# A change to a kernel

A Trainium2 kernel in raw Bass. Each change is traced through the code before it is run; then its result is given, and at the end why.

## The inputs

The reference program's inputs, by name, type and shape:

~~~text
L0_attn_x: float32 [16, 512, 128]
L0_attn_Wq: float32 [128, 128]
L0_attn_bq: float32 [128]
L0_attn_Wk: float32 [128, 128]
L0_attn_bk: float32 [128]
L0_attn_Wv: float32 [128, 128]
L0_attn_bv: float32 [128]
L0_attn_Wo: float32 [128, 128]
L0_attn_bo: float32 [128]
L0_ffn_gate_w: float32 [8, 128]
L0_ffn_w1: float32 [8, 512, 128]
L0_ffn_w2: float32 [8, 128, 512]
L0_ffn_w3: float32 [8, 512, 128]
~~~

## The kernel

This version passes the check below. Parts that the changes do not touch are left out, as marked.

~~~python
from contextlib import ExitStack
import numpy as np
import concourse.bass as bass
from concourse import mybir
P = 128
NB, L, D = 16, 512, 128
NH = 16
DK = D // NH
NT = NB * L
QC = L // P
HG = 4
NG = NH // HG
VW = 32
PARTS = 3
KR = PARTS * PARTS * DK
KPLANES = 2 * PARTS
MB = 3
MR = 2
E, F = 8, 512
FC = F // P
HALVES = 2
TK = HALVES * P
REGION = NT + TK
FULL = 2 * NT // TK - (E - 1)
TILES = FULL + (2 * NT - FULL * TK) // P + E - 1
ROUTED = NB - 3
FIRST = 2 * ROUTED * L // TK - (E - 1)
ROW = 132
SKIP = 1 << 20
IDLE = 24
EPS = 1e-5
JITTER2 = 0.02
SCALE = float(1.0 / np.sqrt(np.float32(DK)))
BIG = 3.0e38
def layer(nc, xT, x, wqT, wkT, wvT, woT, bq, bk, bv, bo, gateT, w1T, w3T, w2T, out):
    f32, bf16, i32 = mybir.dt.float32, mybir.dt.bfloat16, mybir.dt.int32
    ALU, ACT, AXX = mybir.AluOpType, mybir.ActivationFunctionType, mybir.AxisListType.X
    q_parts_d = nc.dram_tensor("q_parts_d", [2, PARTS, DK, NH * L], bf16).ap()
    k_parts_d = nc.dram_tensor("k_parts_d", [2, KPLANES, DK, NH * L], bf16).ap()
    y_d = nc.dram_tensor("y_d", [2 * NT, D], f32).ap()
    rows_d = nc.dram_tensor("rows_d", [E * REGION + E * TK, ROW], f32).ap()
# ... lines 42 to 45 left out
    with ctx:
        def sb(name, shape, dt=f32):
            return ctx.enter_context(nc.sbuf_tensor(name + "_sb", shape, dt))
        def sem(name):
            return ctx.enter_context(nc.semaphore(name))
        regions = [sb(f"region{n}", [P, E * F]) for n in range(4)]
        QS = [regions[n][:, :].bitcast(bf16).rearrange("p (h q) -> p h q", h=NH) for n in (0, 1)]
        KS = [regions[n][:, :].bitcast(bf16).rearrange("p (h q) -> p h q", h=NH) for n in (2, 3)]
        W1, W3, W2 = regions[0], regions[2], regions[1]
        pt_flat = [sb(f"probs{n}", [P, HG * QC * L]) for n in range(2)]
        PT = [t[:, :].rearrange("p (j c q) -> p j c q", j=HG, c=QC) for t in pt_flat]
# ... lines 57 to 68 left out
        upper = sb("upper", [P, P])
        ones = sb("ones", [P, P])
        maxima_sb = [sb(f"{n}_maxima", [P, MB, L], bf16) for n in "qk"]
        QM, KM = ([t[:, n, :] for n in range(MB)] for t in maxima_sb)
        full = [sb(f"full_{n}", [P, L]) for n in "qk"]
        qk_parts = [sb(f"{n}_parts", [P, PARTS, L], bf16) for n in "qk"]
        VE = [sb(f"values{n}", [P, QC, NH, VW]) for n in range(2)]
# ... lines 76 to 80 left out
        TN = sb("TN", [P, NG, L // VW, VW])
# ... lines 82 to 90 left out
        LL = sb("logits", [P, 2, QC, E])
# ... lines 92 to 96 left out
        H = sb("H", [P, 2, QC, E])
# ... lines 98 to 109 left out
        XE = [sb(f"sent{n}", [P, QC, 2, ROW]) for n in range(2)]
# ... lines 111 to 119 left out
        def table(words):
            first = table_at[0]
            table_at[0] += words
            return table_words[:, first:table_at[0]]
# ... lines 124 to 128 left out
        def psum(name, banks):
            return ctx.enter_context(nc.psum_tensor(name, [P, banks, L], f32))
        mx_ps = psum("mx_ps", HG)
        ring_ps = [psum(f"ring_ps{n}", 1) for n in range(3)]
        acc_ps = psum("acc_ps", 1)
        def carve(n, at, words):
            return pt_flat[n][:, at:at + words]
        RING, YRING = 6, 3
        values_flat = VE[0][:, :, :, :].rearrange("p c h v -> p (c h v)")
        XG = [values_flat[:, n * HALVES * ROW:(n + 1) * HALVES * ROW].rearrange("p (w r) -> p w r", w=HALVES)
              for n in range(RING)]
        parts_flat = [t[:, :, :].rearrange("p t q -> p (t q)").bitcast(f32) for t in qk_parts]
        XGT = [parts_flat[1][:, n * TK:(n + 1) * TK] for n in range(2)]
        XB = [QM[0].bitcast(f32), QM[1].bitcast(f32),
              values_flat[:, RING * HALVES * ROW:RING * HALVES * ROW + TK], parts_flat[1][:, 2 * TK:3 * TK]]
        BRING = len(XB)
        at = 0
        SG = [carve(0, at + n * FC * TK, FC * TK).rearrange("p (c q) -> p c q", c=FC) for n in range(2)]
        at += 2 * FC * TK
        HH = [carve(0, at + n * FC * TK, FC * TK).rearrange("p (c q) -> p c q", c=FC) for n in range(2)]
        at += 2 * FC * TK
        YO = [carve(0, at + n * TK, TK).rearrange("p (w d) -> p w d", w=HALVES) for n in range(YRING)]
# ... lines 151 to 153 left out
        def tile_by_expert(first, last):
            words = (last - first) * E
            return [parts_flat[0][0:1, n * words:(n + 1) * words].rearrange("p (t e) -> p t e", e=E) for n in range(2)]
        FRING, RRING = 6, 4
        def carve3(n):
            return carve(1, n * L, L).rearrange("p (c d) -> p c d", c=QC)
        Y0, Y1 = ([carve3(FRING * k + n) for n in range(FRING)] for k in range(2))
        RES = [carve3(2 * FRING + n) for n in range(RRING)]
# ... lines 162 to 189 left out
        s_xg = [sem(f"xg_loaded{n}") for n in range(RING)]
        s_xb_in = [sem(f"row_blocks_loaded{n}") for n in range(BRING)]
        s_turned, s_xgt_ready, s_xgt = sem("rows_turned"), sem("xgt_ready"), sem("xgt_drained")
        s_up, s_lin, s_silu, s_h = sem("up_ready"), sem("lin_ready"), sem("silu_done"), sem("h_done")
# ... lines 194 to 201 left out
        UNITS, STEPS = NB * NG, 2 * QC
        PERIODS = range(-3 * NG, NB * NG)
        def is_unit(u):
            return 0 <= u < UNITS
        def is_seq(b):
            return 0 <= b < NB
        BEHIND = {(0, 3): ("k1", 2), (1, 3): ("v0", 1), (1, 5): ("v1", 1), (1, 7): ("px", -2),
                  (2, 5): ("wo0", -1), (2, 7): ("wo1", -1), (3, 3): ("q0", 3), (3, 5): ("q1", 3), (3, 7): ("k0", 3)}
        ONCE = {(-2 * NG, 4): ("gc", 0), (-2 * NG + 1, 0): ("gw", 0)}
        ROUTE = {(0, 0): range(0, 3), (0, 2): range(3, 6), (0, 4): range(6, 9), (1, 0): range(9, 10), (1, 4): range(10, 13),
# ... lines 212 to 230 left out
        TAIL_RING = {(1, 1): ("px", NB - 2), (5, 0): ("wo0", NB - 1), (5, 1): ("wo1", NB - 1),
                     (15, 1): ("px", NB - 1)}
        TAIL = ring_count
# ... lines 234 to 236 left out
        def half(name):
            return slice(L // 2 * int(name[1]), L // 2 * (int(name[1]) + 1))
        def bank_of(n):
            return ring_ps[n % 3 if n < TAIL else 2][:, 0, :]
        def qk_loaded(u):
            return s_qk_loaded[u % (2 * NG)], UNIT_LOADS * (u // (2 * NG) + 1)
        def maxima_in(u):
            return s_maxima_in[u % MB], MAXIMA_LOADS * (u // MB + 1)
        def stored(b, which):
            return s_parts_stored[which], STORES[which] * (b + 1)
        def score_rows(t, g):
            return t[0:KR, HG * g:HG * (g + 1), :]
        def score_queries(b, g):
            return q_parts_d[b % 2, :, :, HG * g * L:HG * (g + 1) * L].rearrange("t d q -> (t d) q")\
                .unsqueeze(1).to_broadcast([PARTS * DK, PARTS, HG * L])
        def score_keys(b, g):
            first = k_parts_d[b % 2, 1:1 + PARTS, :, HG * g * L:HG * (g + 1) * L]
            return bass.AP(first.tensor, first.offset, [[NH * L, PARTS * DK], [DK * NH * L, PARTS], [1, HG * L]])
        def maxima_rows(t, u, j):
            return t[u % MB][VW * j:VW * (j + 1), :]
        def maxima_queries(u, j):
            b, h = u // NG, HG * (u % NG) + j
            return q_parts_d[b % 2, 0:2, :, h * L:(h + 1) * L].rearrange("t d q -> (t d) q")\
                .unsqueeze(1).to_broadcast([2 * DK, 2, L])
        def maxima_keys(u, j):
            b, h = u // NG, HG * (u % NG) + j
            first = k_parts_d[b % 2, 0:2, :, h * L:(h + 1) * L]
            return bass.AP(first.tensor, first.offset, [[NH * L, 2 * DK], [DK * NH * L, 2], [1, L]])
        def split_no(b, which):
            return 2 * b + which - (b > 0)
        def split_done(b, which):
            return (s_k0_split, 1) if (b, which) == (0, 1) else (s_split, split_no(b, which) + 1)
        def halves(t):
            return HALVES if t < FULL else 1
        def rows_in(t):
            return s_xg[t % RING], 16 * (t // RING + 1)
        def blocks_in(t):
            return s_xb_in[t % BRING], 16 * (P // VW) * (t // BRING + 1)
        def rows_out(t):
            return s_y_out[t % YRING], 16 * sum(halves(n) for n in range(t % YRING, t + 1, YRING))
        def is_tile(t):
            return 0 <= t < TILES
        SPARE, SENT = 16, 16 * 2 * QC
        NORM, LN, RT, SENT_STEPS, OFFS = 8, 2 * QC, 20, QC + 3, QC + 1
        block = ctx.enter_context(nc.Block())
        @block.sync
        def _(sp):
            def load_xT(b):
                if is_seq(b - 2):
                    sp.wait_ge(s_ring_ready, ring_at["v1", b - 2] + 1)
                sp.dma_start(xT_sb[b % 2][:, :], xT[:, b * L:(b + 1) * L]).then_inc(s_xT[b % 2], 16)
            load_xT(0)
            for dst, src in ((wq_sb, wqT), (wk_sb, wkT)):
                sp.dma_start(dst[:, :], src).then_inc(s_weights_qk, 16)
            for dst, src in ((wvg_sb[:, 0:D], wvT), (gate_sb[:, :], gateT)):
                sp.dma_start(dst, src).then_inc(s_weights, 16)
            for j in range(HG):
                sp.dma_start(wo_sb[VW * j:VW * (j + 1), :],
                             woT.rearrange("(g j d) n -> j g d n", j=HG, d=DK)[j]).then_inc(s_weights, 16)
            sp.dma_start(bv_sb[:, :], bv.to_broadcast([P, D])).then_inc(s_weights, 16)
            sp.dma_start(bo_sb[:, :], bo.to_broadcast([P, D])).then_inc(s_weights, 16)
            def load_x(b):
                if is_seq(b - 1):
                    sp.wait_ge(s_ysum, b)
                sp.dma_start(x_sb[:, :, :], x_b[b]).then_inc(s_x, 16)
            def store_parts(b, which):
                sp.wait_ge(*split_done(b, which))
                if is_seq(b - 2):
                    for g in range(NG):
                        sp.wait_ge(*qk_loaded(NG * (b - 2) + g))
                def by_head(planes):
                    return planes.rearrange("t d (h q) -> (d h) t q", q=L)
                if which == 0:
                    sp.dma_start(by_head(q_parts_d[b % 2]), qk_parts[0][:, :, :]).then_inc(s_parts_stored[0], 16)
                else:
                    for n, (i, j) in enumerate(((0, 1), (0, 2), (1, 0))):
                        parts = qk_parts[1][:, i:j + 1:j - i, :] if i < j else qk_parts[1][:, i::-1, :]
                        sp.dma_start(by_head(k_parts_d[b % 2, 2 * n:2 * n + 2]), parts).then_inc(s_parts_stored[1], 16)
            def load_maxima(u):
                b, g = divmod(u, NG)
                if g == 0:
                    for which in range(2):
                        sp.wait_ge(*stored(b, which))
                if u >= MB:
                    sp.wait_ge(s_mx_ready, QC * (u - MB + 1))
                s_loaded = maxima_in(u)[0]
                for j in range(HG):
                    if u >= MB:
                        sp.dma_start(maxima_rows(QM, u, j), maxima_queries(u, j)).then_inc(s_loaded, 16)
                    sp.dma_start(maxima_rows(KM, u, j), maxima_keys(u, j)).then_inc(s_loaded, 16)
            def load_qk(u):
                b, g = divmod(u, NG)
                if g == 0:
                    for which in range(2):
                        sp.wait_ge(*stored(b, which))
                if is_unit(u - 2 * NG):
                    sp.wait_ge(s_ring_ready, ring_at["st", u - 2 * NG, 15] + 1)
                else:
                    sp.wait_ge(s_ones, b % 2 + 1)
                s_loaded = qk_loaded(u)[0]
                if b > 0:
                    sp.dma_start(score_rows(QS[b % 2], g), score_queries(b, g)).then_inc(s_loaded, 16)
                sp.dma_start(score_rows(KS[b % 2], g), score_keys(b, g)).then_inc(s_loaded, 16)
            def move_negmax(u):
                b, g = divmod(u, NG)
                sp.wait_ge(s_m_split, u + 1)
                for t in range(MR):
                    sp.dma_start(QS[b % 2][KR + t:KR + t + 1, HG * g:HG * (g + 1), :]
                                 .rearrange("o h (c q) -> o (h c) q", c=QC),
                                 negmax_parts[u % 2][:, t, :]).then_inc(s_m_loaded[u % 2], 16)
            def load_weights(u, s_loaded, *weights):
                sp.wait_ge(s_ring_ready, ring_at["st", u, 15] + 1)
                words = slice(E * F // NG * (u % NG), E * F // NG * (u % NG + 1))
                for dst, src in weights:
                    sp.dma_start(dst[:, words], src[:, words]).then_inc(s_loaded, 16)
            for p in PERIODS:
                b, g = divmod(p, NG)
                if is_unit(p + 1):
                    move_negmax(p + 1)
                if g == 1 and is_seq(b - 1):
                    load_x(b - 1)
                if g == 1:
                    if is_seq(b + 2):
                        store_parts(b + 2, 0)
                    if b + 2 == 0:
                        store_parts(0, 1)
                if g == 2 and 2 < b + 3 < NB:
                    load_xT(b + 3)
                if g == 3 and 0 < b + 2 < NB:
                    store_parts(b + 2, 1)
                if (b, g) in ((-2, 2), (-1, 0)):
                    load_xT(b + 3)
                if 0 <= p + 6 < MB:
                    load_maxima(p + 6)
                if is_unit(p + 5):
                    load_qk(p + 5)
                if p + 4 >= MB and is_unit(p + 4):
                    load_maxima(p + 4)
                if UNITS - 2 * NG < p <= UNITS - NG:
                    load_weights(p - 1, s_w13, (W1, w1T), (W3, w3T))
                elif p > UNITS - NG:
                    load_weights(p - 1, s_w2, (W2, w2T))
            def pad_end(e):
                sp.wait_ge(s_ends, 1)
                end = sp.value_load(end_i[0:1, e:e + 1], min_val=0, max_val=E * REGION - TK)
                sp.dma_start(rows_d[bass.ds(end, P), :], padrow[:, :]).then_inc(s_pad, 16)
            load_x(NB - 1)
            sp.wait_ge(s_scattered, SPARE + SENT * ROUTED)
            sp.wait_ge(s_tab_done, 1)
            sp.wait_ge(s_pv_ready, UNITS - NG)
            sp.wait_ge(s_mx_ready, QC * UNITS)
            def first_row(t):
                return sp.value_load(row0_i[0:1, t:t + 1], min_val=0, max_val=E * REGION + (E - 1) * TK)
            def load_blocks(t):
                if t >= BRING:
                    sp.wait_ge(s_turned, t - BRING + 1)
                elif t == BRING - 1:
                    sp.wait_ge(*stored(NB - 1, 1))
                row = first_row(t)
                for i in range(P // VW):
                    sp.dma_start(XB[t % BRING][VW * i:VW * (i + 1), :].rearrange("s (j r) -> s j r", r=VW),
                                 rows_d[bass.ds(row, TK), VW * i:VW * (i + 1)].rearrange("(j s) r -> s j r", s=VW))\
                      .then_inc(s_xb_in[t % BRING], 16)
            def load_rows(t):
                if t >= RING:
                    sp.wait_ge(*rows_out(t - RING))
                row = first_row(t)
                sp.dma_start(XG[t % RING][:, 0:halves(t), :], rows_d[bass.ds(row, P * halves(t)), :]
                             .rearrange("(w p) r -> p w r", p=P)).then_inc(s_xg[t % RING], 16)
            for t in range(TILES):
                if t == BRING:
                    load_weights(UNITS - 1, s_w2, (W2, w2T))
                elif RING + 21 <= t < RING + 21 + E:
                    pad_end(t - RING - 21)
                elif t == FIRST:
                    sp.wait_ge(s_scattered, SPARE + SENT * NB)
                    sp.wait_ge(s_pad, 16 * E)
                    sp.wait_ge(s_tab_done, 3)
                if t < FULL:
                    load_blocks(t)
                for n in range(t - 2 if t <= FULL else t, t - 1 if t < FULL else t + 1):
                    if is_tile(n):
                        load_rows(n)
            for t in range(TILES - YRING, TILES):
                sp.wait_ge(*rows_out(t))
            sp.wait_ge(s_pv_ready, UNITS)
            def final_load(b):
                if b >= FRING:
                    sp.wait_ge(s_f_sum, b - FRING + 1)
                for s, rows in enumerate((Y0, Y1)):
                    sp.dma_start(rows[b % FRING], y_f[s, b]).then_inc(s_f_in[b % FRING], 16)
            def final_store(b):
                sp.wait_ge(s_f_norm, b + 1)
                sp.dma_start(out_f[b], RES[b % RRING]).then_inc(s_f_stored[b % RRING], 16)
            for b in range(FRING):
                final_load(b)
            for b in range(NB + 3):
                if b + FRING < NB:
                    final_load(b + FRING)
                if b >= 3:
                    final_store(b - 3)
            for b in range(NB - RRING, NB):
                sp.wait_ge(s_f_stored[b % RRING], 16 * (b // RRING + 1))
        @block.tensor
        def _(pe):
            def ring_bank(*what):
                n = ring_at[what]
                if n >= 3:
                    pe.wait_ge(s_ring_done, n - 2 if n < TAIL else n)
                return bank_of(n)
            def maxima(u, c):
                n = QC * u + c
                if n >= 1:
                    pe.wait_ge(s_mx_done, n)
                if c == 0:
                    pe.wait_ge(*maxima_in(u))
                q, k = QM[u % MB], KM[u % MB]
                for j in range(HG):
                    rows = slice(VW * j, VW * (j + 1))
                    last = nc.tensor.matmul(mx_ps[:, j, :], q[rows, P * c:P * (c + 1)], k[rows, :], start=True, stop=True)
                last.then_inc(s_mx_ready, 1)
            def scores(u, i):
                b, g = divmod(u, NG)
                h, c = HG * g + i // QC, i % QC
                bank = ring_bank("st", u, i)
                if i == 0:
                    pe.wait_ge(*qk_loaded(u))
                    pe.wait_ge(s_m_loaded[u % 2], 16 * MR * (u // 2 + 1))
                nc.tensor.matmul(bank, KS[b % 2][0:KR + MR, h, P * c:P * (c + 1)],
                                 QS[b % 2][0:KR + MR, h, :], start=True, stop=True).then_inc(s_ring_ready, 1)
            def values(u, c):
                b, g = divmod(u, NG)
                if c == 0:
                    if u > 0:
                        pe.wait_ge(s_acc_drained, u)
                    pe.wait_ge(s_v_step, 3 * (b + 1))
                pe.wait_ge(s_ring_done, ring_at["st", u, (HG - 1) * QC + c] + 1)
                for j in range(HG):
                    last = nc.tensor.matmul(acc_ps[VW * j:VW * (j + 1), 0, :], VE[b % 2][:, c, HG * g + j, :],
                                            PT[u % 2][:, j, c, :], start=(c == 0), stop=(c == QC - 1))
                if c == QC - 1:
                    last.then_inc(s_pv_ready, 1)
            def negmax_to_rows(u):
                bank = ring_bank("mT", u)
                pe.wait_ge(s_mx_done, QC * (u + 1))
                nc.tensor.transpose(bank[0:HG * QC, 0:P], rowmax[u % 2][:, :], ident[:, :])\
                  .then_inc(s_ring_ready, 1)
            def behind(name, b):
                bank = ring_bank(name, b)
                if name in ("q0", "q1", "k0", "k1"):
                    if name == "q0":
                        pe.wait_ge(s_xT[b % 2], 16 * (b // 2 + 1))
                    last = nc.tensor.matmul(bank[:, 0:L // 2], (wq_sb if name[0] == "q" else wk_sb)[:, :],
                                            xT_sb[b % 2][:, half(name)], start=True, stop=True)
                elif name == "gc":
                    pe.wait_ge(s_weights, s_weights_last)
                    pe.wait_ge(s_const, 1)
                    pe.wait_ge(s_woh, 1)
                    nc.tensor.matmul(bank[:, 0:E], centre[:, :], gate_sb[:, :], start=True, stop=True)
                    nc.tensor.transpose(bank[:, P:2 * P], wog_sb[:, 0:D], ident[:, :])
                    last = nc.tensor.transpose(bank[:, 2 * P:3 * P], bo_sb[:, :], ident[:, :])
                elif name == "gw":
                    pe.wait_ge(s_ring_done, ring_at["gc", b] + 1)
                    for n in range(2):
                        last = nc.tensor.matmul(bank[:, E * n:E * (n + 1)], ysum[:, n, :], wvg_sb[:, D:D + E],
                                                start=True, stop=True)
                elif name in ("v0", "v1"):
                    for i in range(QC // 2):
                        c = QC // 2 * int(name[1:]) + i
                        last = nc.tensor.matmul(bank[:, (D + E) * i:(D + E) * (i + 1)], xT_sb[b % 2][:, P * c:P * (c + 1)],
                                                wvg_sb[:, :], start=True, stop=True)
                elif name in ("wo0", "wo1"):
                    pe.wait_ge(s_at, b + 1)
                    if b == 0:
                        pe.wait_ge(s_ring_done, ring_at["gw", 0] + 1)
                    for i in range(QC // 2):
                        c = QC // 2 * int(name[2:]) + i
                        last = nc.tensor.matmul(bank[:, (D + E) * i:(D + E) * (i + 1)], attnT[:, P * c:P * (c + 1)],
                                                wog_sb[:, :], start=True, stop=True)
                elif name == "px":
                    pe.wait_ge(s_rt, RT * b + 12)
                    nc.tensor.matmul(bank[:, 0:QC * E], upper[:, :], Hs[:, :, :], start=True, stop=True)
                    last = nc.tensor.matmul(bank[:, QC * E:2 * QC * E], ones[:, :], Hs[:, :, :],
                                            start=True, stop=True)
                last.then_inc(s_ring_ready, 1)
            pe.wait_ge(s_weights_qk, s_weights_qk_last)
            for p in PERIODS:
                b, g = divmod(p, NG)
                for k in range(STEPS):
                    c = k // 2
                    if k % 2 == 0 and is_unit(p + 2):
                        maxima(p + 2, c)
                        if p + 2 in (0, 1):
                            for n in range(8):
                                nc.tensor.matmul(acc_ps[:, 0, :], QM[p + 2][:, 0:P], KM[p + 2][:, :], start=True, stop=True)
                    if is_unit(p):
                        scores(p, 2 * k)
                    if k % 2 == 1 and is_unit(p - 1):
                        values(p - 1, c)
                    if is_unit(p):
                        scores(p, 2 * k + 1)
                    if k == 1 and is_unit(p + 1):
                        negmax_to_rows(p + 1)
                    if (p, k) in ONCE:
                        behind(*ONCE[p, k])
                    if (g, k) in BEHIND:
                        name, off = BEHIND[g, k]
                        if is_seq(b + off):
                            behind(name, b + off)
            def small_tile_in(t):
                pe.wait_ge(*rows_in(t))
                for w in range(halves(t)):
                    last = nc.tensor.transpose(xgt_ps[:, TK * (t % 2) + P * w:TK * (t % 2) + P * (w + 1)],
                                               XG[t % RING][:, w, 0:P], ident[:, :])
                last.then_inc(s_xgt_ready, 1)
            def tile_up(t):
                if t < FULL:
                    pe.wait_ge(s_turned, t + 1)
                else:
                    pe.wait_ge(s_xgt, t - FULL + 1)
                pe.wait_ge(s_w_copied, 2 * t + 1)
                if t >= 1:
                    pe.wait_ge(s_silu, t)
                for c in range(FC):
                    n = P * halves(t)
                    last = nc.tensor.matmul(up_ps[:, c, 0:n], W1T[t % 2][:, P * c:P * (c + 1)], XGT[t % 2][:, 0:n],
                                            start=True, stop=True)
                last.then_inc(s_up, 1)
            def tile_lin(t):
                pe.wait_ge(s_w_copied, 2 * t + 2)
                if t >= 1:
                    pe.wait_ge(s_h, t)
                for c in range(FC):
                    n = P * halves(t)
                    last = nc.tensor.matmul(lin_ps[:, c, 0:n], W3T[t % 2][:, P * c:P * (c + 1)], XGT[t % 2][:, 0:n],
                                            start=True, stop=True)
                last.then_inc(s_lin, 1)
            def tile_down(t):
                if t == 0:
                    pe.wait_ge(s_tab_done, 1)
                    pe.wait_ge(s_ring_done, TAIL)
                if t == FIRST:
                    pe.wait_ge(s_tab_done, 3)
                expert = pe.value_load(woff_i[0:1, t:t + 1], min_val=0, max_val=(E - 1) * F)
                if t == 0:
                    pe.wait_ge(s_w2, 16 * NG)
                pe.wait_ge(s_h, t + 1)
                if t >= 2:
                    pe.wait_ge(s_y, t - 1)
                for w in range(halves(t)):
                    at = TK * (t % 2) + D * w
                    for c in range(FC):
                        last = nc.tensor.matmul(y_ps[:, at:at + D], HH[t % 2][:, c, P * w:P * (w + 1)],
                                                W2[:, bass.ds(expert + c * D, D)], start=(c == 0), stop=(c == FC - 1))
                last.then_inc(s_y_ready, 1)
            def beside(t, place):
                if t == 0:
                    for c in (0, 1) if place == 0 else (2, 3):
                        values(UNITS - 1, c)
                if (t, place) in TAIL_RING:
                    behind(*TAIL_RING[t, place])
            pe.wait_ge(s_mx_done, QC * UNITS)
            for t in range(TILES + 1):
                if is_tile(t):
                    tile_up(t)
                beside(t, 0)
                if FULL <= t + 1 < TILES:
                    small_tile_in(t + 1)
                if is_tile(t - 1):
                    tile_down(t - 1)
                if is_tile(t):
                    tile_lin(t)
                beside(t, 1)
            for n in range(IDLE):
                nc.tensor.matmul(acc_ps[:, 0, :], KS[1][:, 0, 0:P], KS[1][:, 0, :], start=True, stop=True)
            for b in range(NB):
                pe.wait_ge(s_f_in[b % FRING], 16 * 2 * (b // FRING + 1))
                if b >= 4:
                    pe.wait_ge(s_f_norm, b - 3)
                for n, part in enumerate((Y0, Y1)):
                    last = nc.tensor.matmul(sum_ps[b % 4], ident[:, :], part[b % FRING].rearrange("p c d -> p (c d)"),
                                            start=(n == 0), stop=(n == 1))
                last.then_inc(s_f_sum, 1)
        @block.scalar
        def _(act):
            for dst, src in ((bq_sb, bq), (bk_sb, bk)):
                nc.scalar.dma_start(dst[:, :], src).then_inc(s_biases_qk, 16)
            act.wait_ge(s_pool_const, 1)
            nc.scalar.activation(warm[:, :], ones[:, 0:1], ACT.Identity).then_inc(s_warm, 1)
            act.wait_ge(s_biases_qk, 16 * 2)
            def ring_bank(*what):
                act.wait_ge(s_ring_ready, ring_at[what] + 1)
                return bank_of(ring_at[what])
            def exp_chunk(u, i):
                if i == 0 and u >= 2:
                    act.wait_ge(s_pv_ready, u - 1)
                nc.scalar.activation(PT[u % 2][:, i // QC, i % QC, :], ring_bank("st", u, i),
                                     ACT.Exp, scale=SCALE).then_inc(s_ring_done, 1)
            def negmax_rows(u):
                if u >= 2:
                    act.wait_ge(s_m_split, u - 1)
                nc.scalar.activation(negmax[u % 2][:, :], ring_bank("mT", u)[0:HG * QC, 0:P], ACT.Copy)\
                  .then_inc(s_ring_done, 1)
            def behind(name, b):
                if name == "gc":
                    act.wait_ge(s_weights, s_weights_last)
                    nc.scalar.activation(wog_sb[:, 0:D], wo_sb[:, :], ACT.Copy, scale=0.5).then_inc(s_woh, 1)
                bank = ring_bank(name, b)
                if name in ("q0", "q1", "k0", "k1"):
                    which = int(name[0] == "k")
                    if b > 0:
                        act.wait_ge(*split_done(b - 1, which))
                    done = nc.scalar.activation(full[which][:, half(name)], bank[:, 0:L // 2], ACT.Identity,
                                                bias=(bq_sb, bk_sb)[which][:, 0:1])
                elif name == "gc":
                    nc.scalar.activation(wvg_sb[:, D:D + E], bank[:, 0:E], ACT.Copy)
                    done = nc.scalar.activation(ysum[:, 0:2, :], bank[:, P:3 * P].rearrange("p (n d) -> p n d", n=2), ACT.Copy)
                elif name == "gw":
                    nc.scalar.activation(wog_sb[:, D:D + E], bank[:, 0:E], ACT.Copy)
                    done = nc.scalar.activation(bog_sb[:, :], bank[:, E:2 * E], ACT.Copy)
                elif name in ("v0", "v1"):
                    chunks = slice(QC // 2 * int(name[1:]), QC // 2 * (int(name[1:]) + 1))
                    if b == 0:
                        act.wait_ge(s_const_dve, 10)
                    if b >= 2:
# ... lines 662 to 679 left out
            def load_first_queries(u):
                act.wait_ge(*stored(0, 0))
                act.wait_ge(s_ones, 1)
                if u < MB:
                    for j in range(HG):
                        nc.scalar.dma_start(maxima_rows(QM, u, j), maxima_queries(u, j)).then_inc(maxima_in(u)[0], 16)
                nc.scalar.dma_start(score_rows(QS[0], u), score_queries(0, u)).then_inc(qk_loaded(u)[0], 16)
            def magnitudes(b):
                act.wait_ge(s_logits, b + 1)
                if b > 0:
                    act.wait_ge(s_rt, RT * b)
                nc.scalar.activation(mags[:, :, :], LL[:, 0, :, :], ACT.Abs).then_inc(s_mags, 1)
            def routing_exp(b):
                act.wait_ge(s_rt, RT * b + 8)
                nc.scalar.activation(expd[:, :, :, :], dist[:, :, :, :], ACT.Exp, scale=-1.0).then_inc(s_expd, 1)
            def normed_rows(b, c):
                if c == 0:
                    act.wait_ge(s_rstd, 4 * (b + 1))
                nc.scalar.activation(XE[b % 2][:, c, 0, 0:D], ysum[:, c, :], ACT.Identity, scale=rstd[:, c:c + 1],
                                     bias=shift[:, c:c + 1]).then_inc(s_sent_step, 1)
            def copy_weights(t):
                if t >= 2:
                    act.wait_ge(s_lin, t - 1)
                if t == FIRST:
                    act.wait_ge(s_tab_done, 3)
                expert = act.value_load(woff_i[0:1, t:t + 1], min_val=0, max_val=(E - 1) * F)
                for to, held in ((W1T, W1), (W3T, W3)):
                    nc.scalar.activation(to[t % 2], held[:, bass.ds(expert, F)], ACT.Copy, scale=2.0)\
                      .then_inc(s_w_copied, 1)
# ... lines 709 to 739 left out
            def small_tile_in(t):
                act.wait_ge(s_xgt_ready, t - FULL + 1)
                n = P * halves(t)
                nc.scalar.activation(XGT[t % 2][:, 0:n], xgt_ps[:, TK * (t % 2):TK * (t % 2) + n], ACT.Copy)\
                  .then_inc(s_xgt, 1)
# ... lines 745 to 776 left out
        def _(dve):
            V = nc.vector
            step_of = [0]
            def cst(ins):
                step_of[0] += 1
                ins.then_inc(s_const_dve, 1)
                dve.wait_ge(s_const_dve, step_of[0])
            two_ones = float(np.array([0x3F803F80], np.uint32).view(np.float32)[0])
            V.memset(regions[2][64:P, :], two_ones).then_inc(s_ones, 1)
            def clear(n):
                cst(V.memset(VE[n][:, :, :, :], 0.0))
                cst(V.memset(VE[n][:, :, :, 2 * DK], 1.0))
                cst(V.memset(VE[n][:, :, :, 2 * DK + 1], 1.0))
                cst(V.tensor_scalar(VE[n][:, 0, :, 2 * DK + 1], VE[n][:, 0, :, 2 * DK + 1], notkey0[:, 0:1],
                                    None, ALU.mult))
                cst(V.memset(XE[n][:, :, :, :], 0.0))
# ... lines 793 to 805 left out
            def maxima(u, c):
                n = QC * u + c
                if c == 0 and u >= 2:
                    dve.wait_ge(s_ring_ready, ring_at["mT", u - 2] + 1)
                dve.wait_ge(s_mx_ready, n + 1)
                V.tensor_reduce(rowmax[u % 2][:, :].rearrange("p (j c) -> p j c", c=QC)[:, :, c], mx_ps[:, :, :], axis=AXX,
                                op=ALU.max, negate=True).then_inc(s_mx_done, 1)
            def sums_by_query(u):
                b, g = divmod(u, NG)
                if g == 0 and b > 0:
                    dve.wait_ge(s_norm, NORM * (b - 1) + 7)
                dve.wait_ge(s_pv_ready, u + 1)
                V.transpose(TN[:, g, :, :].rearrange("p c v -> p (c v)"), acc_ps[:, 0, :]).then_inc(s_acc_drained, 1)
            SUMS = TN[:, :, :, :].rearrange("p g c v -> p (g c) v")
            def second_sums(b):
                dve.wait_ge(s_acc_drained, NG * (b + 1))
                dve.wait_ge(s_norm, NORM * b)
                V.scalar_tensor_tensor(out=recips[:, 1, :], in0=SUMS[:, :, 2 * DK], scalar=1e-9, in1=SUMS[:, :, 2 * DK + 1],
                                       op0=ALU.mult, op1=ALU.max).then_inc(s_norm, 1)
            def reciprocals(b):
                dve.wait_ge(s_norm, NORM * b + 2)
                V.reciprocal(recips[:, 0, :], recips[:, 0, :]).then_inc(s_norm, 1)
            def attn_to_rows(b):
                dve.wait_ge(s_norm, NORM * (b + 1))
                if b > 0:
                    dve.wait_ge(s_ring_ready, ring_at["wo1", b - 1] + 1)
                V.transpose(attnT[:, :], attn[:, :, :, :].rearrange("p c g d -> p (c g d)")).then_inc(s_at, 1)
            def ln_stats(b, chunks):
                dve.wait_ge(s_ysum, b + 1)
                for c in chunks:
                    V.bn_stats(stats[:, c, :], ysum[:, c, :]).then_inc(s_ln, 1)
            def ln_moments(b, chunks):
                if b > 0:
                    dve.wait_ge(s_rstd, 4 * b)
                for c in chunks:
                    dve.wait_ge(s_ln, LN * b + c + QC)
                    V.bn_aggr(meanvar[:, c, :], stats[:, c, :]).then_inc(s_ln, 1)
            H1, H2 = H[:, 0, :, :], H[:, 1, :, :]
            L1, L2 = LL[:, 0, :, :], LL[:, 1, :, :]
            def per_chunk(x):
                return x.unsqueeze(2).to_broadcast([P, QC, E])
            def per_choice(x):
                return x.unsqueeze(1).to_broadcast([P, 2, QC, E])
            def route(rb, step):
                par = rb % 2
                def rt(n):
                    dve.wait_ge(s_rt, RT * rb + n)
# ... lines 853 to 910 left out
            def tb(ins):
                step_of_tab[0] += 1
                ins.then_inc(s_tab, 1)
                dve.wait_ge(s_tab, step_of_tab[0])
            def whole_tiles(n, rows):
                tb(V.tensor_copy(tabi[:, :], n))
                tb(V.tensor_scalar(tabi[:, :], tabi[:, :], rows.bit_length() - 1, None, ALU.logical_shift_right))
                tb(V.tensor_copy(tiles, tabi[:, :]))
            def running_sum():
                of, into = padded[:, 0, :], padded[:, 1, :]
                tb(V.tensor_copy(of[:, E:2 * E], tiles))
                for shift in (1, 2):
                    tb(V.tensor_tensor(into[:, E:2 * E], of[:, E:2 * E], of[:, E - shift:2 * E - shift], ALU.add))
                    of, into = into, of
                tb(V.tensor_tensor(cum, of[:, E:2 * E], of[:, E - 4:2 * E - 4], ALU.add))
            def tile_places(first, last):
                ge, gn = tile_by_expert(first, last)
                which = slice(first, last)
                def by_tile(x):
                    return x.unsqueeze(1).to_broadcast([1, last - first, E])
                tb(V.tensor_scalar(move, tiles, -1.0, None, ALU.mult))
                tb(V.tensor_tensor(move, move, start, ALU.subtract))
                tb(V.tensor_tensor(move[:, 0:E - 1], move[:, 0:E - 1], start[:, 1:E], ALU.add))
                tb(V.tensor_tensor(ge, tile_no[:, 0:last - first].unsqueeze(2).to_broadcast([1, last - first, E]),
                                   by_tile(cum), ALU.is_ge))
                tb(V.tensor_reduce(expert[:, which], ge, axis=AXX, op=ALU.add))
            def tile_steps(first, last):
                ge, gn = tile_by_expert(first, last)
                no = tile_step[:, 0:last - first]
                tb(V.tensor_tensor(gn, ge, move.unsqueeze(1).to_broadcast([1, last - first, E]), ALU.mult))
                tb(V.tensor_reduce(no, gn, axis=AXX, op=ALU.add))
            def tile_rows(first, last, rows):
                which = slice(first, last)
                no = tile_step[:, 0:last - first]
                tb(V.tensor_tensor(no, tile_no[:, 0:last - first], no, ALU.add))
                tb(V.tensor_tensor(no, no, start[:, 0:1].to_broadcast([1, last - first]), ALU.add))
                tb(V.tensor_scalar(row0[:, which], expert[:, which], float(REGION), None, ALU.mult))
                tb(V.scalar_tensor_tensor(out=row0[:, which], in0=no, scalar=float(rows), in1=row0[:, which],
                                          op0=ALU.mult, op1=ALU.add))
                tb(V.tensor_copy(row0_i[:, which], row0[:, which]))
                tb(V.tensor_scalar(woff[:, which], expert[:, which], float(E - 1), float(F), ALU.min, ALU.mult))
                V.tensor_copy(woff_i[:, which], woff[:, which]).then_inc(s_tab_done, 1)
            def take(n):
                tb(V.tensor_scalar(upto, cum, float(n), None, ALU.min))
                tb(V.tensor_tensor(upto[:, 1:E], upto[:, 1:E], cum[:, 0:E - 1], ALU.subtract))
                tb(V.tensor_scalar(upto, upto, 0.0, None, ALU.max))
                tb(V.tensor_tensor(taken, taken, upto, ALU.add))
            def first_tables():
                dve.wait_ge(*stored(NB - 1, 0))
                dve.wait_ge(s_offs, OFFS * ROUTED + 1)
                tb(V.memset(padded[:, :, :], 0.0))
                tb(V.memset(taken, 0.0))
                tb(V.memset(start, 0.0))
                tb(V.tensor_tensor(cnt, offs[0:1, 0, :], eoff[0:1, :], ALU.subtract))
                whole_tiles(cnt, TK)
                running_sum()
                tile_places(0, FIRST)
            def full_by_expert():
                tb(V.tensor_tensor(cnt, offs[0:1, QC, :], eoff[0:1, :], ALU.subtract))
                whole_tiles(cnt, TK)
                tb(V.tensor_tensor(tiles, tiles, taken, ALU.subtract))
                tb(V.tensor_copy(start, taken))
                running_sum()
            def rest_by_expert():
                tb(V.tensor_scalar_add(cnt, cnt, float(P - 1)))
                whole_tiles(cnt, P)
                tb(V.tensor_scalar(start, taken, float(HALVES), None, ALU.mult))
                tb(V.tensor_tensor(tiles, tiles, start, ALU.subtract))
                running_sum()
            LAST_ROUTES = ((UNITS - 2, 4), (UNITS - 1, 0))
# ... lines 981 to 1059 left out
            def turn_rows(t):
                dve.wait_ge(*blocks_in(t))
                if t == 0:
                    dve.wait_ge(*stored(NB - 1, 1))
                if t >= 2:
                    dve.wait_ge(s_lin, t - 1)
                V.transpose(XGT[t % 2][:, :], XB[t % BRING]).then_inc(s_turned, 1)
            turn_rows(0)
            for t in range(TILES + 1):
# ... lines 1069 to 1107 left out
        def _(pool):
            G = nc.gpsimd
            step_of = [0]
            def cst(ins):
                step_of[0] += 1
                ins.then_inc(s_pool_const, 1)
                pool.wait_ge(s_pool_const, step_of[0])
            cst(G.memset(ones[:, :], 1.0))
            cst(G.affine_select(out=ident[:, :], in_=ones[:, :], compare_op=ALU.is_equal, fill=0.0, base=0,
                                pattern=[[-1, P]], channel_multiplier=1))
            cst(G.affine_select(out=upper[:, :], in_=ones[:, :], compare_op=ALU.is_gt, fill=0.0, base=0,
                                pattern=[[1, P]], channel_multiplier=-1))
            cst(G.tensor_scalar(centre[:, :], ident[:, :], -1.0 / D, 2.0, ALU.add, ALU.mult))
            cst(G.memset(minushalf[:, :], -0.5))
            cst(G.iota(rev[:, :, :], pattern=[[0, QC], [-1, E]], base=E, channel_multiplier=0,
                       allow_small_or_imprecise_dtypes=True))
            cst(G.iota(eoff[:, :], pattern=[[REGION // 64, E]], base=0, channel_multiplier=0,
                       allow_small_or_imprecise_dtypes=True))
            cst(G.tensor_scalar(eoff[:, :], eoff[:, :], 64.0, None, ALU.mult))
            cst(G.iota(partition[:, :], pattern=[[0, 1]], base=0, channel_multiplier=1,
                       allow_small_or_imprecise_dtypes=True))
            cst(G.tensor_scalar(notkey0[:, :], partition[:, :], 0.0, None, ALU.is_gt))
            cst(G.iota(dest[:, :, :], pattern=[[NT, 2], [P, QC]], base=0, channel_multiplier=1,
                       allow_small_or_imprecise_dtypes=True))
            cst(G.iota(tile_no[:, :], pattern=[[1, TILES]], base=0, channel_multiplier=0,
                       allow_small_or_imprecise_dtypes=True))
            cst(G.memset(padrow[:, :], 0.0))
            cst(G.memset(padrow[:, D:D + 1].bitcast(i32), SKIP))
            G.memset(rank[:, :], 0.0).then_inc(s_const, 1)
            def split_negmax(u):
                pool.wait_ge(s_ring_done, ring_at["mT", u] + 1)
                if u >= 2:
                    pool.wait_ge(s_m_loaded[u % 2], 16 * MR * (u // 2))
                G.tensor_copy(negmax_parts[u % 2][:, 0, :], negmax[u % 2][:, :]).then_inc(s_m_split_step, 1)
                pool.wait_ge(s_m_split_step, u + 1)
                G.tensor_tensor(negmax_parts[u % 2][:, 1, :], negmax[u % 2][:, :], negmax_parts[u % 2][:, 0, :],
                                ALU.subtract).then_inc(s_m_split, 1)
            def split_lead(b, which):
                n = split_no(b, which)
                exact, parts = full[which], qk_parts[which]
                pool.wait_ge(s_ring_done, ring_at[("q1", "k1")[which], b] + 1)
                if b > 0:
                    pool.wait_ge(*stored(b - 1, which))
                G.tensor_copy(parts[:, 0, :], exact[:, :]).then_inc(s_split_step, 1)
                pool.wait_ge(s_split_step, 3 * n + 1)
                G.tensor_tensor(exact[:, :], exact[:, :], parts[:, 0, :], ALU.subtract).then_inc(s_split_step, 1)
            def split_rest(b, which):
                n = split_no(b, which)
                exact, parts = full[which], qk_parts[which]
                pool.wait_ge(s_split_step, 3 * n + 2)
                G.tensor_copy(parts[:, 1, :], exact[:, :]).then_inc(s_split_step, 1)
                pool.wait_ge(s_split_step, 3 * n + 3)
                G.tensor_tensor(parts[:, 2, :], exact[:, :], parts[:, 1, :], ALU.subtract).then_inc(s_split, 1)
            def values_with_bias(b):
                VEb = VE[b % 2]
                pool.wait_ge(s_ring_done, ring_at["v1", b] + 1)
                if b == 0:
                    pool.wait_ge(s_weights, s_weights_last)
                G.tensor_tensor(VEb[:, :, :, 0:DK], VEb[:, :, :, DK:2 * DK],
                                bv_sb[:, :].rearrange("p (h d) -> p h d", h=NH).unsqueeze(1)
                                           .to_broadcast([P, QC, NH, DK]), ALU.add).then_inc(s_v_step, 1)
            def values_without_key0(b):
                VEb = VE[b % 2]
                pool.wait_ge(s_v_step, 3 * b + 1)
                G.tensor_scalar(VEb[:, 0, :, DK:2 * DK], VEb[:, 0, :, 0:DK], notkey0[:, 0:1], None,
                                ALU.mult).then_inc(s_v_step, 1)
                G.tensor_copy(VEb[:, 1:QC, :, DK:2 * DK], VEb[:, 1:QC, :, 0:DK]).then_inc(s_v_step, 1)
            SUMS = TN[:, :, :, :].rearrange("p g c v -> p (g c) v")
            z = SUMS[:, :, 2 * DK]
            product, second, inverse2 = (recips[:, n, :] for n in range(3))
            def by_head(t):
                return t[:, :, :, :].rearrange("p g c d -> p (g c) d")
            def per_head(n):
                return recips[:, n, :].unsqueeze(2).to_broadcast([P, NG * L // VW, DK])
            def product_of_sums(b):
                pool.wait_ge(s_norm, NORM * b + 1)
                G.tensor_tensor(product, second, z, ALU.mult).then_inc(s_norm, 1)
            def normalise_second(b):
                pool.wait_ge(s_norm, NORM * b + 3)
                G.tensor_tensor(inverse2, product, z, ALU.mult).then_inc(s_norm, 1)
                pool.wait_ge(s_norm, NORM * b + 4)
                G.tensor_tensor(product, product, second, ALU.mult).then_inc(s_norm, 1)
                G.tensor_tensor(by_head(T2), SUMS[:, :, DK:2 * DK], per_head(2), ALU.mult).then_inc(s_norm, 1)
            def normalise_first(b):
                pool.wait_ge(s_norm, NORM * b + 6)
                G.tensor_tensor(by_head(T1), SUMS[:, :, 0:DK], per_head(0), ALU.mult).then_inc(s_norm, 1)
            def normalised_sum(b):
                pool.wait_ge(s_norm, NORM * b + 7)
                if b > 0:
                    pool.wait_ge(s_at, b)
                G.tensor_tensor(attn[:, :, :, :].rearrange("p c g d -> p g c d"), T1[:, :, :, :], T2[:, :, :, :],
                                ALU.add).then_inc(s_norm, 1)
            def add_bo(b):
                pool.wait_ge(s_x, 16 * (b + 1))
                if b == 0:
                    pool.wait_ge(s_weights, s_weights_last)
                G.tensor_tensor(x_sb[:, :, :], x_sb[:, :, :],
                                bo_sb[:, :].unsqueeze(1).to_broadcast([P, QC, D]), ALU.add).then_inc(s_xb, 1)
            def residual(b):
                pool.wait_ge(s_ring_done, ring_at["wo1", b] + 1)
                if b > 0:
                    pool.wait_ge(s_logits, b)
                G.tensor_tensor(pregate[:, :, :], attn_out[:, :, D:D + E], xgate[b % 3][:, :, :], ALU.add)\
                 .then_inc(s_pre, 1)
                pool.wait_ge(s_xb, b + 1)
                if b > 0:
                    pool.wait_ge(s_sent_step, SENT_STEPS * b)
                G.tensor_tensor(ysum[:, :, :], attn_out[:, :, 0:D], x_sb[:, :, :], ALU.add).then_inc(s_ysum, 1)
# ... lines 1216 to 1237 left out
            def finish_sent(b):
                first, second = XE[b % 2][:, :, 0, 0:D], XE[b % 2][:, :, 1, 0:D]
                pool.wait_ge(s_sent_step, SENT_STEPS * b + QC)
                G.tensor_copy(second, first).then_inc(s_sent_step, 1)
                G.tensor_copy(XE[b % 2][:, :, :, D].bitcast(i32).rearrange("p c s -> p s c"), dest[:, :, :])\
                 .then_inc(s_sent_step, 1)
                pool.wait_ge(s_sent_step, SENT_STEPS * b + QC + 2)
                G.tensor_scalar(dest[:, :, :], dest[:, :, :], float(L), None, ALU.add).then_inc(s_sent_step, 1)
            def count_rows(b):
                pool.wait_ge(s_ring_done, ring_at["px", b] + 1)
                if b > 0:
                    pool.wait_ge(s_rt, RT * (b - 1) + 18)
                if b == ROUTED + 1:
                    pool.wait_ge(s_tab_done, 1)
                if b > 0:
                    pool.wait_ge(s_offs, OFFS * b)
                G.tensor_copy(offs[:, 0, :], offs[:, QC, :] if b > 0 else eoff[:, :]).then_inc(s_offs, 1)
                for c in range(QC):
                    pool.wait_ge(s_offs, OFFS * b + 1 + c)
                    G.tensor_tensor(offs[:, c + 1, :], offs[:, c, :], prefix[:, 1, c, :], ALU.add).then_inc(s_offs, 1)
            def scatter(b, s, chunks=range(QC)):
                pool.wait_ge(s_rt, RT * (b + 1))
                pool.wait_ge(s_sent_step, SENT_STEPS * (b + 1))
                for c in chunks:
                    G.indirect_dma_start(rows_d, bass.IndirectOffsetOnAxis(ap=pos[b % 2][:, s, c:c + 1], axis=0),
                                         XE[b % 2][:, c, s, :], None).then_inc(s_scattered, 16)
# ... lines 1264 to 1266 left out
            def beside_reduction(p, w):
                if is_unit(p + 2):
                    pool.wait_ge(s_mx_ready, QC * (p + 2) + w + 1)
            def chunk(n):
                return n // QC, range(n % QC, n % QC + 1)
            def scatter_chunk(b, n):
                if is_seq(b):
                    scatter(b, *chunk(n))
# ... lines 1275 to 1387 left out
_SHAPES = {
# ... lines 1389 to 1392 left out
def kernel(**inputs):
# ... lines 1394 to 1397 left out
    def by_element(t):
        return t.reshape(NH, DK, -1).swapaxes(0, 1).reshape(t.shape)
# ... lines 1400 to 1412 left out
    args = [nc.dram_tensor(k, list(_SHAPES[k]), mybir.dt.float32, kind="ExternalInput").ap() for k in _SHAPES]
    out = nc.dram_tensor("out", [NT, D], mybir.dt.float32, kind="ExternalOutput").ap()
# ... lines 1415 to 1418 left out
~~~

## The check

Each version is built for the chip and then run in the instruction-level simulator with its race detector on. The run must end, and the outputs must be finite and agree with the reference within bounds. A version can fail by a data race, a semaphore race, a deadlock, NaN or inf, wrong values, a read of memory that it has not written, or a refusal by the build. The simulator fills memory that was never written with NaN and refuses most reads of bytes that still belong to an earlier tile.

## Change 1, to the kernel above

~~~diff
--- before.py
+++ after.py
@@ -404,7 +404,7 @@
                 sp.dma_start(XG[t % RING][:, 0:halves(t), :], rows_d[bass.ds(row, P * halves(t)), :]
                              .rearrange("(w p) r -> p w r", p=P)).then_inc(s_xg[t % RING], 16)
             for t in range(TILES):
-                if t == BRING:
+                if t == 2:
                     load_weights(UNITS - 1, s_w2, (W2, w2T))
                 elif RING + 21 <= t < RING + 21 + E:
                     pad_end(t - RING - 21)
@@ -533,6 +533,9 @@
                         scores(p, 2 * k)
                     if k % 2 == 1 and is_unit(p - 1):
                         values(p - 1, c)
+                    if p == 0:
+                        for n in range(2):
+                            nc.tensor.matmul(acc_ps[:, 0, :], QM[0][:, 0:P], KM[0][:, :], start=True, stop=True)
                     if is_unit(p):
                         scores(p, 2 * k + 1)
                     if k == 1 and is_unit(p + 1):
~~~

### Trace

1. Hunks, in order.
   - Hunk 1, on sync: the last `load_weights(UNITS - 1, s_w2, (W2, w2T))` moves from tile 4 (`BRING = len(XB)` = 4) to tile 2. It touches `regions[1]`, `s_w2` and the wait on `s_ring_ready`.
   - Hunk 2, on tensor: in period p = 0, each of the 8 steps k gets two matmuls. They write the bank `acc_ps[:, 0, :]` and read `QM[0][:, 0:P]` and `KM[0][:, :]`, with no wait and no increment.

2. Hunk 1: can the earlier load overwrite live bytes? Unit 63 takes words 3072 to 4095 of `regions[1]`, which are heads 12 to 15 of `QS[1]`. Their last reader is `scores(63, 15)`. The function itself waits `s_ring_ready >= ring_at["st", 63, 15] + 1` before its DMA, and that line travels with the call.

3. Hunk 1: can the earlier wait block sync for ever? Ahead of it sync has issued `load_blocks(0)` and `load_blocks(1)`; `load_blocks(2)` and `load_rows(0)` come behind it. The printed period code for unit 63 needs `qk_loaded(63)` and `s_m_loaded[1]`. Both come from sync's period loop, which is over. `rows_in` and `blocks_in` are waited for only in tile work. No cycle appears in the printed lines. The count for `pe.wait_ge(s_w2, 16 * NG)` is still 64: units 60, 61 and 62 in periods 61 to 63, plus this one. The `elif` arms begin at t = 27 and t = FIRST = 45, so none is displaced.

4. Hunk 2, the output: is `acc_ps` in use at p = 0? `values(p - 1, c)` is not called, since unit -1 is no unit. The first real group starts in p = 1 with `start=(c == 0)`, on the same engine. The Trainium skill's TensorE page says matmuls start and complete in program order. DVE first reads the bank after `dve.wait_ge(s_pv_ready, u + 1)` with u = 0, an increment made in p = 1. The bank is free. Operands are bf16 in SBUF, K = 128, M = 128, N = 512, one bank: legal.

5. Hunk 2, the inputs: who else writes `QM[0]` and `KM[0]`? With MB = 3, units 0, 3, 6 and so on share slot 0. `load_maxima(3)` is issued by `if p + 4 >= MB and is_unit(p + 4)` when sync is in its period p = -1. Its guard is `sp.wait_ge(s_mx_ready, QC * (u - MB + 1))`, which is 4. `maxima(0, 3)` raises that semaphore to 4 in PE period -2.

6. The last eight of the old warming matmuls in PE period -2 also read `QM[0]` after that increment. Is the slot already exposed there? In period -1 sync runs `move_negmax(0)` first. It waits `s_m_split >= 1`, which pool raises after `s_ring_done` for `("mT", 0)`, drained from the transpose `negmax_to_rows(0)` at PE p = -1, k = 1. That transpose follows the warming matmuls in PE order, so they are finished before slot 0 is rewritten. Likewise slot 1: `load_maxima(4)` in sync p = 0 follows `move_negmax(1)`, hence PE p = 0, k = 1.

7. Does the same chain cover the new reads? They sit in PE p = 0, after the p = -1 transpose, so `move_negmax(0)` does not cover them. Sync's other work in p = -1 before `load_maxima(3)` is:
   - `store_parts(1, 1)`, which waits for `split_done(1, 1)`, fed by "k1" of sequence 1 at PE p = -4, k = 3;
   - `load_qk(4)`, which waits for `stored(1, 0)`, `stored(1, 1)` and `s_ones` at 2.

   None of these requires a PE instruction of period 0. The DMA may write slot 0 while, or before, the new matmuls read it.

8. Could the opposite order hold, with the load complete before the reads? PE waits `maxima_in(3)`, which is `s_maxima_in[0]` at its second level, only in `maxima(3, 0)` at p = 1. In p = 0 it waits `maxima_in(2)` on `s_maxima_in[2]`, `qk_loaded(0)`, `s_m_loaded[0]` at 32, `s_mx_done` and ring counts. The `s_m_loaded[0]` DMAs are issued before `load_maxima(3)`, and issue order proves nothing about the later DMA. All 16 new matmuls therefore read slot 0 with no order against the eight DMAs into `QM[0]` and `KM[0]`.

9. Does it reach the results? The products land in `acc_ps` and are overwritten at p = 1, so wrong values are unlikely. The access pair itself is unordered in both directions on every schedule. The left-out `behind` and `route` lines belong to the scalar and later engines; the deciding sync and tensor programs are printed.

10. Forecast: the moved weight load should hold. The new matmuls at p = 0 read `QM[0]` and `KM[0]` against unit 3's refill, whose only guard is released back in period -2, with the rest of sync's path reaching no further than PE p = -1, k = 1. The race detector should report that SBUF race first.

Verdict before the run: it fails with a data race (chance of passing: 4 in 100).

### Result

The version failed with a data race.

~~~text
RaceCondition: Single-core race (core 0)
READ(k_maxima_sb) without proper synchronization with prior op WRITE(k_maxima_sb) that updates maxima_operands_loaded0 to 160, but this READ only waited on maxima_operands_loaded0 >= 128. The prior op is SDMA packets on HWDGE queue of SP (qSPDynamicHW) engines 0,1,2,3,4,5,6,7,8,9,10,11,12,13,14,15 (#42 on engine 0).
Prior Instruction I-112 :  SP DMACopy out=[dt.bfloat16@k_maxima_sb_set:[[1536, 32], [1, 1], [1, 512]]] in=[dt.bfloat16@k_parts_d_set+6144:[[8192, 16], [65536, 2], [1, 512]]] queue=qSPDynamicHW mode=Copy oob_is_err=True cce_op=AluOpType.bypass single_packet=False ant_dge_precooked=False  update:S[maxima_operands_loaded0]+=16
Current Instruction I-4596 :  PE Matmult out=[dt.float32@acc_ps_set:[[512, 128], [1, 512]]] in=[dt.bfloat16@k_maxima_sb_set:[[1536, 128], [1, 512]], dt.bfloat16@q_maxima_sb_set:[[1536, 128], [1, 128]]] start_tensor_calc=True stop_tensor_calc=True tile_size=(128, 128) tile_position=(0, 0) 
~~~

## Trying a fix

Step 7 found this, with step 8: I-4596 is a new period-0 matmul; I-112 is load_maxima(3) writing KM[0] for head 12. PE waited for 128 on maxima_operands_loaded0 in maxima(0, 0); that load's first query and key copies raise it to 144, then 160.

~~~diff
--- before.py
+++ after.py
@@ -536,5 +536,5 @@
                     if p == 0:
                         for n in range(2):
-                            nc.tensor.matmul(acc_ps[:, 0, :], QM[0][:, 0:P], KM[0][:, :], start=True, stop=True)
+                            nc.tensor.matmul(acc_ps[:, 0, :], QM[2][:, 0:P], KM[2][:, :], start=True, stop=True)
                     if is_unit(p):
                         scores(p, 2 * k + 1)
~~~

maxima(2, 0) waits for slot 2 before the new reads. Its refill, load_maxima(5), follows move_negmax(2) on sync, whose s_m_split >= 3 descends from the transpose at PE p = 1, k = 1, behind all 16 matmuls. Counts and space stay unchanged. The remaining risk is a fault the race hid, such as one in the earlier weight load; its own wait and total of 64 make that unlikely. Chance of passing: 93 in 100.

The patched version passed the check.

The run confirms that the named race is gone with all 16 matmuls kept; the patched version was not run on a chip. The patch cures the fault: both sides of slot 2 are ordered by waits already there. `s_mx_ready` at 12 alone would not do, since `maxima(2, 3)` at k = 6 precedes the last reads. No wait is added and no overlap is given up. The moved weight load was not tested alone.

## Why change 1 failed

A read must be ordered with the refill of its bytes, either by waiting for the load or by holding it back; the rule comes from the message. Before the change, slot 0's last reads for unit 0 lay in PE period -2, ahead of the transpose behind `move_negmax(0)`.

On a chip (not run) the code points to no wrong output. The reads cannot alter the loaded bytes, and `values(0, 0)` overwrites the `acc_ps` bank with `start=(c == 0)` at p = 1, before DVE reads it.

The trace in hindsight. The forecast was right. Steps 5 to 8 decided it, and they hold. Step 7's "None of these requires a PE instruction of period 0" leans on Pool's main program and the second `s_ones` increment, which are not printed; the result settles the pair named in the message. Step 6's chain, moved on to slot 2, is what the repair rests on. Its functions are printed, but the lines where scalar and Pool call `negmax_rows` and `split_negmax` are left out; there the repair rests on the passing run. Steps 2 and 3, which cleared the moved `load_weights`, are supported by the patched version, which keeps that move and passes, though no run tested the move alone.

To carry over. When filler matmuls are added in a later period and read a rotating buffer, check which unit's refill may already be issued into that slot, and whether the reading engine waits for that refill or holds it back. A result that is thrown away does not order the read.
